# Attention A: the transposes of the probabilities rotate over three PSUM banks, with the waits in `score_a` and `turn_a` and the banks in `evac_pa` reworked

A Trainium2 kernel in raw Bass, reviewed for correctness before it was run.

## The reference

~~~python
import numpy as np
import jax
import jax.numpy as jnp
def _softmax(x, axis=-1):
    return jax.nn.softmax(x, axis=axis)
def _gelu(x):
    return jax.nn.gelu(x, approximate=True)
def _silu(x):
    return jax.nn.silu(x)
def _sigmoid(x):
    return jax.nn.sigmoid(x)
def _layernorm(x, axis=-1, eps=1e-05):
    m = jnp.mean(x, axis=axis, keepdims=True)
    v = jnp.var(x, axis=axis, keepdims=True)
    return (x - m) / jnp.sqrt(v + eps)
def _scatter_add(tgt, idx, src, axis=0):
    return tgt.at[idx].add(src)
def _segment_sum(src, seg, n):
    return jax.ops.segment_sum(src, seg, n)
kernel_name = 'mk_flamingo_gated_d2_seqx_r4_f535c4'
def setup_inputs(seed: int=0):
    np.random.seed(seed)
    _w = jnp.asarray
    def _rec_inputs():
        import jax
        import jax.numpy as jnp
        _rk = jax.random.key(seed)
        x = -0.0003929 + 0.9999 * jax.random.normal(jax.random.fold_in(_rk, 1), (8, 512, 256), jnp.float32)
        _lenS = 512 - jax.random.randint(jax.random.fold_in(_rk, 7), (8,), 0, max(1, 512 // 4) + 1, jnp.int32)
        _lenS2 = 1601 - jax.random.randint(jax.random.fold_in(_rk, 8), (8,), 0, max(1, 1601 // 4) + 1, jnp.int32)
        _ctx_1024P = jax.random.normal(jax.random.fold_in(_rk, 11), (8, 16, 256), jnp.float32)
        _ctx_1024c = jax.random.dirichlet(jax.random.fold_in(_rk, 511), 0.3 * jnp.ones((16,), jnp.float32), (8, 1601))
        _ctx_1024t = jnp.einsum('bsk,bkd->bsd', _ctx_1024c, _ctx_1024P)
        _ctx_1024t = _ctx_1024t * jax.lax.rsqrt(jnp.mean(jnp.square(_ctx_1024t)) + 1e-12) * 0.953939
        ctx_1024 = 2.81802e-05 + 1.00001 * (_ctx_1024t + 0.3 * jax.random.normal(jax.random.fold_in(_rk, 611), (8, 1601, 256), jnp.float32))
        _validS = jnp.arange(512)[None, :] < _lenS[:, None]
        _validS2 = jnp.arange(1601)[None, :] < _lenS2[:, None]
        _causal = jnp.tril(jnp.ones((512, 512), dtype=bool))
        mask_BxSxS2_ff0 = jnp.where(jnp.ones((8, 512, 1601), dtype=bool), 0.0, -1000000000.0).astype(jnp.float32)
        mask_1x1xSxS2_if1 = jnp.where(jnp.ones((1, 1, 512, 1601), dtype=bool), 1, 0).astype(jnp.int32)
        _g = jax.random.normal(jax.random.fold_in(_rk, 9001), (2, 2), jnp.float32)
        _g = jnp.sign(_g) * jnp.maximum(jnp.abs(_g), 1.0) + (_g == 0) * 1.0
        g_xattn = _g[0]
        g_ffn = _g[1]
        return (x, ctx_1024, mask_BxSxS2_ff0, mask_1x1xSxS2_if1, g_xattn, g_ffn)
    x, ctx_1024, mask_BxSxS2_ff0, mask_1x1xSxS2_if1, g_xattn, g_ffn = _rec_inputs()
    def _L0_xattn_setup():
        import jax, jax.numpy as jnp
        import numpy as np
        B, L, J, D_MODEL, N_HIDDEN = (8, 512, 512, 256, 256)
        key = jax.random.key(seed)
        ks = jax.random.split(key, 6)
        scale = 1.0 / np.sqrt(D_MODEL)
        return {'q': jax.random.normal(ks[0], (B, L, D_MODEL), dtype=jnp.float32), 'k': jax.random.normal(ks[1], (B, J, D_MODEL), dtype=jnp.float32), 'v': jax.random.normal(ks[2], (B, J, D_MODEL), dtype=jnp.float32), 'mask': jnp.zeros((B, L, J), dtype=jnp.float32), 'W_q': jax.random.normal(ks[3], (N_HIDDEN, D_MODEL), dtype=jnp.float32) * scale, 'W_k': jax.random.normal(ks[4], (N_HIDDEN, D_MODEL), dtype=jnp.float32) * scale, 'W_v': jax.random.normal(ks[5], (N_HIDDEN, D_MODEL), dtype=jnp.float32) * scale}
    _L0_xattn_all = _L0_xattn_setup()
    _L0_xattn_in = {k: v for k, v in _L0_xattn_all.items() if k in ('W_q', 'W_k', 'W_v')}
    del _L0_xattn_all
    def _L0_ffn_setup():
        import jax, jax.numpy as jnp
        import numpy as np
        N_HEAD = 16
        N_ACTIVE = 4
        D_MODEL = 256
        D_ATTN = 64
        B = 4
        S = 512
        key = jax.random.key(seed)
        ks = jax.random.split(key, 6)
        sc = 1.0 / np.sqrt(D_MODEL).astype(np.float32)
        return {'x': jax.random.normal(ks[0], (B, S, D_MODEL), jnp.float32), 'Wq': jax.random.normal(ks[1], (D_MODEL, N_HEAD * D_ATTN), jnp.float32) * sc, 'bq': jnp.zeros((N_HEAD * D_ATTN,), jnp.float32), 'Wk': jax.random.normal(ks[2], (D_MODEL, N_HEAD * D_ATTN), jnp.float32) * sc, 'bk': jnp.zeros((N_HEAD * D_ATTN,), jnp.float32), 'Wv': jax.random.normal(ks[3], (D_MODEL, N_HEAD * D_ATTN), jnp.float32) * sc, 'bv': jnp.zeros((N_HEAD * D_ATTN,), jnp.float32), 'Wr': jax.random.normal(ks[4], (D_MODEL, N_HEAD), jnp.float32) * sc, 'br': jnp.zeros((N_HEAD,), jnp.float32), 'Wo': jax.random.normal(ks[5], (N_ACTIVE * D_ATTN, D_MODEL), jnp.float32) * (1.0 / np.sqrt(N_ACTIVE * D_ATTN).astype(np.float32)), 'bo': jnp.zeros((D_MODEL,), jnp.float32)}
    _L0_ffn_all = _L0_ffn_setup()
    _L0_ffn_in = {k: v for k, v in _L0_ffn_all.items() if k in ('Wq', 'bq', 'Wk', 'bk', 'Wv', 'bv', 'Wr', 'br', 'Wo', 'bo')}
    del _L0_ffn_all
    def _L1_xattn_setup():
        import jax, jax.numpy as jnp
        import numpy as np
        D_MODEL = 256
        HEADS = 16
        D_K = D_MODEL // HEADS
        key = jax.random.key(seed)
        ks = jax.random.split(key, 12)
        B, S = (4, 512)
        s = 1.0 / np.sqrt(D_MODEL)
        return {'q': jax.random.normal(ks[0], (B, S, D_MODEL), jnp.float32), 'k': jax.random.normal(ks[1], (B, S, D_MODEL), jnp.float32), 'v': jax.random.normal(ks[2], (B, S, D_MODEL), jnp.float32), 'mask': jnp.ones((1, 1, S, S), jnp.int32), 'w_q': jax.random.normal(ks[3], (D_MODEL, D_MODEL), jnp.float32) * s, 'b_q': jnp.zeros((D_MODEL,), jnp.float32), 'w_k': jax.random.normal(ks[4], (D_MODEL, D_MODEL), jnp.float32) * s, 'b_k': jnp.zeros((D_MODEL,), jnp.float32), 'w_v': jax.random.normal(ks[5], (D_MODEL, D_MODEL), jnp.float32) * s, 'b_v': jnp.zeros((D_MODEL,), jnp.float32), 'w_o': jax.random.normal(ks[6], (D_MODEL, D_MODEL), jnp.float32) * s, 'b_o': jnp.zeros((D_MODEL,), jnp.float32)}
    _L1_xattn_all = _L1_xattn_setup()
    _L1_xattn_in = {k: v for k, v in _L1_xattn_all.items() if k in ('w_q', 'b_q', 'w_k', 'b_k', 'w_v', 'b_v', 'w_o', 'b_o')}
    del _L1_xattn_all
    def _L1_ffn_setup():
        import jax, jax.numpy as jnp
        import numpy as np
        D_MODEL = 256
        MLP_DIM = 1024
        N_EXPERTS = 8
        B, T = (4, 256)
        key = jax.random.key(seed)
        ks = jax.random.split(key, 7)
        scale_in = (1.0 / D_MODEL) ** 0.5
        scale_out = (1.0 / MLP_DIM) ** 0.5
        bound_g = (1.0 / D_MODEL) ** 0.5
        w_gate = jax.random.uniform(ks[0], (D_MODEL, N_EXPERTS), minval=-bound_g, maxval=bound_g, dtype=jnp.float32)
        b_gate = jax.random.uniform(ks[1], (N_EXPERTS,), minval=-bound_g, maxval=bound_g, dtype=jnp.float32)
        W1 = jax.random.uniform(ks[2], (N_EXPERTS, D_MODEL, MLP_DIM), minval=-scale_in, maxval=scale_in, dtype=jnp.float32)
        b1 = jnp.zeros((N_EXPERTS, MLP_DIM), dtype=jnp.float32)
        W2 = jax.random.uniform(ks[3], (N_EXPERTS, MLP_DIM, D_MODEL), minval=-scale_out, maxval=scale_out, dtype=jnp.float32)
        b2 = jnp.zeros((N_EXPERTS, D_MODEL), dtype=jnp.float32)
        x = jax.random.normal(ks[4], (B, T, D_MODEL), dtype=jnp.float32)
        return {'x': x, 'w_gate': w_gate, 'b_gate': b_gate, 'W1': W1, 'b1': b1, 'W2': W2, 'b2': b2}
    _L1_ffn_all = _L1_ffn_setup()
    _L1_ffn_in = {k: v for k, v in _L1_ffn_all.items() if k in ('w_gate', 'b_gate', 'W1', 'b1', 'W2', 'b2')}
    del _L1_ffn_all
    return {'x': x, 'ctx_1024': ctx_1024, 'mask_BxSxS2_ff0': mask_BxSxS2_ff0, 'mask_1x1xSxS2_if1': mask_1x1xSxS2_if1, 'g_xattn': g_xattn, 'g_ffn': g_ffn, 'L0_xattn_W_q': _L0_xattn_in['W_q'], 'L0_xattn_W_k': _L0_xattn_in['W_k'], 'L0_xattn_W_v': _L0_xattn_in['W_v'], 'L0_ffn_Wq': _L0_ffn_in['Wq'], 'L0_ffn_bq': _L0_ffn_in['bq'], 'L0_ffn_Wk': _L0_ffn_in['Wk'], 'L0_ffn_bk': _L0_ffn_in['bk'], 'L0_ffn_Wv': _L0_ffn_in['Wv'], 'L0_ffn_bv': _L0_ffn_in['bv'], 'L0_ffn_Wr': _L0_ffn_in['Wr'], 'L0_ffn_br': _L0_ffn_in['br'], 'L0_ffn_Wo': _L0_ffn_in['Wo'], 'L0_ffn_bo': _L0_ffn_in['bo'], 'L1_xattn_w_q': _L1_xattn_in['w_q'], 'L1_xattn_b_q': _L1_xattn_in['b_q'], 'L1_xattn_w_k': _L1_xattn_in['w_k'], 'L1_xattn_b_k': _L1_xattn_in['b_k'], 'L1_xattn_w_v': _L1_xattn_in['w_v'], 'L1_xattn_b_v': _L1_xattn_in['b_v'], 'L1_xattn_w_o': _L1_xattn_in['w_o'], 'L1_xattn_b_o': _L1_xattn_in['b_o'], 'L1_ffn_w_gate': _L1_ffn_in['w_gate'], 'L1_ffn_b_gate': _L1_ffn_in['b_gate'], 'L1_ffn_W1': _L1_ffn_in['W1'], 'L1_ffn_b1': _L1_ffn_in['b1'], 'L1_ffn_W2': _L1_ffn_in['W2'], 'L1_ffn_b2': _L1_ffn_in['b2']}
def reference(x, ctx_1024, mask_BxSxS2_ff0, mask_1x1xSxS2_if1, g_xattn, g_ffn, L0_xattn_W_q, L0_xattn_W_k, L0_xattn_W_v, L0_ffn_Wq, L0_ffn_bq, L0_ffn_Wk, L0_ffn_bk, L0_ffn_Wv, L0_ffn_bv, L0_ffn_Wr, L0_ffn_br, L0_ffn_Wo, L0_ffn_bo, L1_xattn_w_q, L1_xattn_b_q, L1_xattn_w_k, L1_xattn_b_k, L1_xattn_w_v, L1_xattn_b_v, L1_xattn_w_o, L1_xattn_b_o, L1_ffn_w_gate, L1_ffn_b_gate, L1_ffn_W1, L1_ffn_b1, L1_ffn_W2, L1_ffn_b2):
    import jax
    import jax.numpy as jnp
    def _L0_xattn_ref(q, k, v, mask, W_q, W_k, W_v):
        import jax, jax.numpy as jnp
        import numpy as np
        B, L, J, D_MODEL, N_HIDDEN = (8, 512, 512, 256, 256)
        qp = jnp.einsum('bld,hd->blh', q, W_q)
        kp = jnp.einsum('bjd,hd->bjh', k, W_k)
        vp = jnp.einsum('bjd,hd->bjh', v, W_v)
        scores = jnp.einsum('blh,bjh->blj', qp, kp) / jnp.sqrt(jnp.float32(N_HIDDEN)).astype(qp.dtype)
        scores = scores + mask
        attn = jax.nn.softmax(scores, axis=-1)
        return jnp.einsum('blj,bjh->blh', attn, vp)
    def _L0_ffn_ref(x, Wq, bq, Wk, bk, Wv, bv, Wr, br, Wo, bo):
        import jax, jax.numpy as jnp
        import numpy as np
        N_HEAD = 16
        N_ACTIVE = 4
        D_MODEL = 256
        D_ATTN = 64
        B = 4
        S = 512
        b, s, _ = x.shape
        dist = jax.nn.softmax(jnp.mean(x @ Wr + br, axis=1), axis=-1)
        _, idx = jax.lax.top_k(dist, N_ACTIVE)
        idx = jnp.sort(idx, axis=-1)
        def proj(W, bias):
            return (x @ W + bias).reshape(b, s, N_HEAD, D_ATTN).transpose(0, 2, 1, 3)
        Q = proj(Wq, bq)
        K = proj(Wk, bk)
        V = proj(Wv, bv)
        gather = lambda t: jnp.take_along_axis(t, idx[:, :, None, None], axis=1)
        Qs, Ks, Vs = (gather(Q), gather(K), gather(V))
        scale = 1.0 / jnp.sqrt(jnp.asarray(D_ATTN, x.dtype))
        score = jax.nn.softmax(jnp.einsum('bhqd,bhkd->bhqk', Qs, Ks) * scale, axis=-1)
        O = jnp.einsum('bhqk,bhkd->bhqd', score, Vs)
        O = O.transpose(0, 2, 1, 3).reshape(b, s, N_ACTIVE * D_ATTN)
        return O @ Wo + bo
    def _L1_xattn_ref(q, k, v, mask, w_q, b_q, w_k, b_k, w_v, b_v, w_o, b_o):
        import jax, jax.numpy as jnp
        import numpy as np
        D_MODEL = 256
        HEADS = 16
        D_K = D_MODEL // HEADS
        B, S, _ = q.shape
        def split_heads(x):
            return x.reshape(B, -1, HEADS, D_K).transpose(0, 2, 1, 3)
        query = split_heads(q @ w_q.T + b_q)
        key = split_heads(k @ w_k.T + b_k)
        value = split_heads(v @ w_v.T + b_v)
        scores = jnp.einsum('bhqd,bhkd->bhqk', query, key) / np.sqrt(D_K)
        scores = jnp.where(mask == 0, jnp.float32(-1000000000.0), scores)
        attn = jax.nn.softmax(scores, axis=-1)
        x = jnp.einsum('bhqk,bhkd->bhqd', attn, value)
        x = x.transpose(0, 2, 1, 3).reshape(B, S, D_MODEL)
        return x @ w_o.T + b_o
    def _L1_ffn_ref(x, w_gate, b_gate, W1, b1, W2, b2):
        import jax, jax.numpy as jnp
        import numpy as np
        D_MODEL = 256
        MLP_DIM = 1024
        N_EXPERTS = 8
        B, T = (4, 256)
        b, t, d = x.shape
        x_flat = x.reshape(b * t, d)
        logits = x_flat @ w_gate + b_gate
        probs = jax.nn.softmax(logits, axis=-1)
        route_p = jnp.max(probs, axis=-1)
        route_idx = jnp.argmax(probs, axis=-1)
        h = jnp.einsum('nd,edm->enm', x_flat, W1) + b1[:, None, :]
        h = jax.nn.relu(h)
        y = jnp.einsum('enm,emd->end', h, W2) + b2[:, None, :]
        n = b * t
        out = y[route_idx, jnp.arange(n)] * route_p[:, None]
        return out.reshape(b, t, d)
    x = x + jnp.tanh(g_xattn[0]) * _L0_xattn_ref(_layernorm(x, axis=-1), ctx_1024, ctx_1024, mask_BxSxS2_ff0, L0_xattn_W_q, L0_xattn_W_k, L0_xattn_W_v)
    x = x + jnp.tanh(g_ffn[0]) * _L0_ffn_ref(_layernorm(x, axis=-1), L0_ffn_Wq, L0_ffn_bq, L0_ffn_Wk, L0_ffn_bk, L0_ffn_Wv, L0_ffn_bv, L0_ffn_Wr, L0_ffn_br, L0_ffn_Wo, L0_ffn_bo)
    x = x + jnp.tanh(g_xattn[1]) * _L1_xattn_ref(_layernorm(x, axis=-1), ctx_1024, ctx_1024, mask_1x1xSxS2_if1, L1_xattn_w_q, L1_xattn_b_q, L1_xattn_w_k, L1_xattn_b_k, L1_xattn_w_v, L1_xattn_b_v, L1_xattn_w_o, L1_xattn_b_o)
    x = x + jnp.tanh(g_ffn[1]) * _L1_ffn_ref(_layernorm(x, axis=-1), L1_ffn_w_gate, L1_ffn_b_gate, L1_ffn_W1, L1_ffn_b1, L1_ffn_W2, L1_ffn_b2)
    return x
_drawn_inputs = setup_inputs
def setup_inputs(seed=0):
    import zlib
    import numpy as np
    out = dict(_drawn_inputs(seed))
    spreads = {'g_ffn': (-1.0, 0.6),
     'L0_ffn_bq': (0.0, 0.8),
     'L0_ffn_bk': (0.0, 0.8),
     'L0_ffn_bv': (0.0, 0.1),
     'L0_ffn_br': (0.0, 0.1),
     'L0_ffn_bo': (0.0, 0.1),
     'L1_xattn_b_q': (0.0, 0.449),
     'L1_xattn_b_k': (0.0, 0.8),
     'L1_xattn_b_v': (0.0, 0.1),
     'L1_xattn_b_o': (0.0, 0.1),
     'L1_ffn_b1': (0.0, 0.8),
     'L1_ffn_b2': (0.0, 0.454)}
    factors = {'L1_ffn_b_gate': 6.312}
    for name, (base, spread) in spreads.items():
        noise = np.random.default_rng([zlib.crc32(name.encode()), seed]).standard_normal(out[name].shape)
        drawn = base * np.exp(spread * noise) if base else spread * noise
        out[name] = jnp.asarray(drawn.astype(out[name].dtype))
    for name, factor in factors.items():
        out[name] = (out[name] * factor).astype(out[name].dtype)
    return out
~~~

## The kernel before

This version passed the check below.

Parts that the change does not touch are left out, as marked.

~~~python
from contextlib import ExitStack
import numpy as np
import concourse.bass as bass
from concourse import mybir
from concourse.bass import IndirectOffsetOnAxis
F32 = mybir.dt.float32
BF16 = mybir.dt.bfloat16
I32 = mybir.dt.int32
U32 = mybir.dt.uint32
ALU = mybir.AluOpType
ACT = mybir.ActivationFunctionType
AX = mybir.AxisListType
B, S, C, D = 8, 512, 1601, 256
P = 128
QT = S // P
KD = D // P
CT = -(-C // P)
CL = C - (CT - 1) * P
EPS = 1e-5
A_CH = [(0, 512), (512, 512), (1024, 512), (1536, C - 1536)]
M_N = C // 4
M_CH = [(0, M_N), (M_N, M_N), (2 * M_N, M_N), (3 * M_N, C - 3 * M_N)]
NCH = 4
HALF = 2 * M_N
HB, DB, ACTIVE = 16, 64, 4
HC, DC = 16, 16
GH = 4
NG = HC // GH
KPART = ((0, 3), (3, 2), (5, 1))
QPART = (0, 0, 0, 1, 1, 2)
NR = len(QPART)
ROWS = NR * DC
STK = ROWS + 3
NSC = GH * QT * NCH
VP = -(-CT // 2)
UN = CT * GH
NU = NG * UN
RING = 8
NE, FF = 8, 1024
FM = FF // P
TOK = B * S
NT = TOK // P
TS = 256
ET = TOK // TS + NE
MASKED = -float(2.0 ** 100)
MB, F0, F1, F2, SB, VB = (0, 1), 2, 3, 4, (5, 6), 7
MT = (46, 46, 46, 47)
FIRST, LAST = (3, 3, 3, 11), (43, 43, 43, 44)
U_V = list(range(VP))
U_O1, U_O2 = (8, 10), (12, 14)
U_S = [16 + i for i in range(8)] + [31 + i for i in range(8)]
U_T = [23, 24, 25, 26, 27, 28, 29, 30, 38, 39, 40, 41, 43, 45, 46, 48]
U_PV = [50 + i for i in range(10)]
U_XD, U_GATE, U_OA = (53, 56), 58, (62, 63)
U_XB, U_RL = (73, 75), 78
U_K = [67, 76, 80, 84, 160, 163, 166, 169]
U_QB, U_KB, U_VB = (94, 95), (97, 98), (100, 101)
U_SB = [103 + 3 * k + 3 * (k >= 4) for k in range(8)]
U_TB = [U_SB[i // 2] + (4, 6)[i % 2] for i in range(16)]
U_PVB, U_OB, U_XC, U_QC = (120, 135), (137, 138), (148, 150), (152, 153)
U_XA, U_QG = (180, 183), (187, 190)
class Ticks:
    def __init__(self, sem):
        self.sem, self.base, self.n = sem, 0, 0
    def tick(self):
        self.n += 1
        return self.sem, 1
    def now(self):
        return self.base + self.n
def rows(c):
    return P if c < CT - 1 else CL
def chunks(g, v):
    first, last = FIRST[g], LAST[g]
    upto = [min(max(-(-NSC * (w - first + 1) // (last - first + 1)), 0), NSC) for w in (v - 1, v)]
    return range(*upto)
def chunk(i):
    half, r = i // (NSC // 2), i % (NSC // 2)
    return r // (QT * 2), r // 2 % QT, 2 * half + r % 2
def s_bank(g, v):
    return SB[((UN + 1) * g + v + (v >= MT[g])) % 2]
def norms(b):
    return (4 * b + 2 + (b < B - 1), 4 * b + 4, 4 * b + 5, 4 * b + 6)
def past(engine, signal, n):
    if not isinstance(n, int) or n > 0:
        engine.wait_ge(signal, n)
def flamingo(nc, a):
    ctx_stack = ExitStack()
    with ctx_stack:
        def sem(name):
            return ctx_stack.enter_context(nc.semaphore(name))
        def sb(name, shape, dt):
            return ctx_stack.enter_context(nc.sbuf_tensor(name, shape, dt))
        PS = ctx_stack.enter_context(nc.psum_tensor("PS", [P, 8, 512], F32))
        ident = sb("ident", [P, P], F32)
        identb = sb("identb", [P, P], BF16)
        gA = sb("gA", [P, KD, D], F32)
        wvA = sb("wvA", [P, KD, D], F32)
        woB = sb("woB", [P, KD, D], F32)
        wrB = sb("wrB", [P, KD, HB], F32)
        brB = sb("brB", [1, HB], F32)
        wqC = sb("wqC", [P, KD, D], F32)
        wkC = sb("wkC", [P, KD, D], F32)
        wvC = sb("wvC", [P, KD, D], F32)
        woC = sb("woC", [P, KD, D], F32)
        bqC = sb("bqC", [P, KD], F32)
        bkC = sb("bkC", [P, KD], F32)
        bvC = sb("bvC", [P, D], F32)
        boB = sb("boB", [P, D], F32)
        boC = sb("boC", [P, D], F32)
        wgD = sb("wgD", [P, KD, NE], F32)
        bgD = sb("bgD", [P, NE], F32)
        tg = sb("tg", [P, 4], F32)
        mhalf = sb("mhalf", [P, QT], F32)
        mflag = sb("mflag", [P, 2], I32)
        expert = sb("expert", [P, NT], F32)
        weight = sb("weight", [P, NT], F32)
        bs = sb("bs", [P, 2, 3], F32)
        st = sb("st", [P, QT, 6], F32)
        mv = sb("mv", [P, QT, 2], F32)
        vpe = sb("vpe", [P, QT], F32)
        rstd = sb("rstd", [P, QT], F32)
        small = sb("small", [P, 64], F32)
        mxA, nmA, rsA, rcA = (small[:, 0:4], small[:, 4:8], small[:, 8:12], small[:, 12:16])
        msum = small[:, 16:18]
        rt = sb("rt", [1, 8, HB], F32)
        rti = sb("rti", [1, 2, 8], U32)
        nmB = sb("nmB", [P, ACTIVE * QT], F32)
        rsB = sb("rsB", [P, ACTIVE * QT], F32)
# ... lines 129 to 139 left out
        def carve(region, size):
            at = [0]
            def take(dims, dt, parts=P):
                n = int(np.prod(dims)) * (4 if dt in (F32, I32, U32) else 2)
                words = -(-n // 4)
                ap = region[0:parts, at[0]:at[0] + words]
# ... lines 146 to 152 left out
                if len(dims) > 1:
                    ap = ap.rearrange(f"p ({' '.join(names)}) -> p {' '.join(names)}",
                                      **{k: v for k, v in zip(names, dims)})
                return ap
            return take
        R_AB = 10882
        R = 47536
# ... lines 160 to 162 left out
        eA = [take([C], F32) for _ in range(2)]
        ptA = take([CT, S], F32)
        qgA = take([KD, S], F32)
        otA = qgA
# ... lines 167 to 177 left out
        qs = [take([GH, S], BF16) for _ in range(3)]
        mraw = regC[:, 0:CT * S].bitcast(I32).rearrange("p (c q) -> p c q", c=CT)
        pr = [take([S], F32) for _ in range(RING)]
        zeros = regC[:, 2 * (GH * C // 2) + 3 * (GH * S // 2):][:, 0:8 * D]
        maskT = take([CT, S], BF16)
        xin = take([QT, D], F32)
        xw = take([QT, D], F32)
        xc = take([QT, D], F32)
        xn = take([QT, D], F32)
        xT = take([KD, S], F32)
        ctxN = take([CT, D], F32)
        ctxT = take([KD, C], F32)
        vc = take([CT, HC, DC + 1], F32)
        oc = take([S], F32)
        ao = take([QT, D], F32)
# ... lines 193 to 228 left out
        dramK = nc.dram_tensor("dramK", (B, HC, 3 * DC, C), BF16, kind="Internal").ap()
        dramQ = nc.dram_tensor("dramQ", (B, HC, ROWS, S), BF16, kind="Internal").ap()
        dramX = nc.dram_tensor("dramX", (B, P, QT, D), F32, kind="Internal").ap()
        dramN = nc.dram_tensor("dramN", (B, P, QT, D), F32, kind="Internal").ap()
        dramS = nc.dram_tensor("dramS", (ET * TS, D), F32, kind="Internal").ap()
        dramY = nc.dram_tensor("dramY", (ET * TS, D), F32, kind="Internal").ap()
# ... lines 235 to 242 left out
        v_var, g_rstd, v_xn, pe_xT, a_xT = (sem(n) for n in ("v_var", "g_rstd", "v_xn", "pe_xT", "a_xT"))
        pe_qg, a_qg, pe_sA, v_ttr, v_nmA, a_expA, pe_ptA, a_ptA, pe_otA, a_otA, v_rcA, pe_oA, v_oA = (
            sem(n) for n in ("pe_qg", "a_qg", "pe_sA", "v_ttr", "v_nmA", "a_expA", "pe_ptA", "a_ptA", "pe_otA",
                             "a_otA", "v_rcA", "pe_oA", "v_oA"))
        v_ms, pe_rl, v_rm, a_re, v_idx, pe_kp, a_kh, v_kr, g_ks, g_xb = (
# ... lines 248 to 268 left out
        NW = 17
        block = ctx_stack.enter_context(nc.Block())
        @block.sync
        def _(sp):
# ... lines 273 to 302 left out
            def load_k(n, g, half):
                c0, c1 = (0, HALF) if half == 0 else (HALF, C)
                for i in range(2):
                    sp.wait_ge(kd_stored[i], 48 * (4 * n + 2 * (g // 2) + half + 1))
# ... lines 307 to 344 left out
            def iteration(b):
                n, ab, o = b + 1, b < B - 1, b > 0
                for u in range(NU):
                    g, v = u // UN, u % UN
                    if v == 0:
                        past(sp, pe_st, NU * b + u)
                        if g < NG - 1:
                            load_k(b, g + 1, 1)
# ... lines 353 to 356 left out
                    if v == 30 and (g < NG - 2 or ab):
                        sp.wait_ge(pe_st, NU * b + u - 2)
                        if g < NG - 2:
                            load_k(b, g + 2, 0)
                        else:
                            load_k(n, g + 2 - NG, 0)
                    if v == MT[g] + 1 and (g < NG - 1 or ab):
                        if g < NG - 1:
                            copy_m(b, g + 1)
                        else:
                            copy_m(n, 0)
                    fill(u, n, ab, o, norms(b)[0])
            sp.wait_ge(ld["ctxT"], 16)
            sp.dma_start(mraw[:, 0:CT - 1, :],
                         a["C_maskT"][0:(CT - 1) * P, :].rearrange("(c p) q -> p c q", p=P)).then_inc(ld["mT"], 16)
            sp.dma_start(mraw[0:CL, CT - 1, :], a["C_maskT"][(CT - 1) * P:C, :]).then_inc(ld["mT"], 16)
            sp.wait_ge(g_set, 4)
            for i in range(ET * TS // (P * 8)):
# ... lines 375 to 438 left out
        def _(pool):
# ... lines 440 to 446 left out
            def load_ctx(n):
                src = a["ctx"][bass.ds(n, 1)].rearrange("o c n -> (o c) n")
                pool.dma_start(ctxN[:, 0:CT - 1, :], src[0:(CT - 1) * P, :].rearrange("(c p) n -> p c n", p=P)
                               ).then_inc(ld["ctxN"], 16)
                pool.dma_start(ctxN[0:CL, CT - 1, :], src[(CT - 1) * P:C, :]).then_inc(ld["ctxN"], 16)
            def load_ctxT(n):
                pool.dma_start(ctxT, a["ctxT"][bass.ds(n, 1)].rearrange("o (k p) c -> p (o k) c", p=P)
# ... lines 454 to 522 left out
            def iteration(b):
                n, ab, o = b + 1, b < B - 1, b > 0
                LD, LB, LC, LA = norms(b)
# ... lines 526 to 540 left out
                                              bass.bass_isa.ReduceOp.max).then_inc(g_set, 1)
                next_loads(u, 0)
            for b in range(B):
                iteration(b)
            for u in range(NU):
                fill(u, B + 1, False, True, 0, 0, 0, 4 * B - 1)
            pool.wait_ge(pe_oC, 2 * B)
            pool.wait_ge(v_gd, B)
            pool.memset(lt, 1.0).then_inc(g_set, 1)
            pool.memset(onesD, 1.0).then_inc(g_set, 1)
            pool.wait_ge(g_set, 10)
            pool.affine_select(out=lt, in_=lt, compare_op=ALU.is_gt, fill=0.0, base=0,
                               pattern=[[1, P]], channel_multiplier=-1).then_inc(g_set, 1)
            for ramp, n in ((iota_e, NE), (iota_k, NE * 2), (iota_t, ET)):
                pool.iota(ramp, pattern=[[1, n]], base=0, channel_multiplier=0,
                          allow_small_or_imprecise_dtypes=True).then_inc(g_set, 1)
            pool.wait_ge(big_loaded, 16)
            pool.wait_ge(v_slot, 1)
            pool.wait_ge(s_zeroed, 16 * (ET * TS // (P * 8)))
            for t in range(NT):
                pool.indirect_dma_start(out=dramS, out_offset=IndirectOffsetOnAxis(ap=slot[:, t:t + 1], axis=0),
                                        in_=big[:, t, :], in_offset=None).then_inc(scattered, 16)
            pool.wait_ge(scattered, 16 * NT)
            for par in range(2):
                pool.wait_ge(ys_stored[par], 16 * (ET // 2))
            for t in range(NT):
                pool.indirect_dma_start(out=big[:, t, :], out_offset=None, in_=dramY,
                                        in_offset=IndirectOffsetOnAxis(ap=slot[:, t:t + 1], axis=0)
                                        ).then_inc(gathered[t // QT], 16)
        @block.scalar
        def _(act):
            act.wait_ge(ld["w"], 16 * NW)
            act.activation(tg[:], tg[:], ACT.Tanh).then_inc(a_set, 1)
            def evac_xT(L, k):
                act.wait_ge(pe_xT, 2 * L + k + 1)
                act.activation(xT[:, k, :], PS[:, F2, :], ACT.Copy).then_inc(a_xT, 1)
            def exp_a(n, t):
                act.wait_ge(v_nmA, QT * n + t + 1)
                act.activation(eA[t % 2], eA[t % 2], ACT.Exp, bias=nmA[:, t:t + 1],
                               accum_out=rsA[:, t:t + 1]).then_inc(a_expA, 1)
            def evac_pa(n, i):
                t, j = i // 4, i % 4
                act.wait_ge(pe_ptA, 16 * n + i + 1)
                if j < 3:
                    act.activation(ptA[:, 4 * j:4 * j + 4, t * P:(t + 1) * P],
                                   PS[:, F2, :].rearrange("p (c q) -> p c q", c=4), ACT.Copy).then_inc(a_ptA, 1)
                else:
                    act.activation(ptA[0:CL, CT - 1, t * P:(t + 1) * P], PS[0:CL, F2, 0:P],
                                   ACT.Copy).then_inc(a_ptA, 1)
            def high_k(n, u):
                w = M_CH[u % NCH][1]
                act.wait_ge(pe_kp, 8 * n + u + 1)
                past(act, kd_stored[u % 2], 48 * (4 * n + u // 2))
                act.activation(kp[u % 2][:, 0, 0:w], PS[:, (F0, F1)[u % 2], 0:w], ACT.Identity,
                               bias=bkC[:, u // NCH:u // NCH + 1]).then_inc(a_kh, 1)
            def exp_b(n, k):
                for h in range(2):
                    i = 2 * k + h
                    act.wait_ge(v_nmB, 16 * n + i + 1)
                    past(act, pe_tB, 16 * n + i - 3)
                    act.activation(pB[i % 4], PS[:, (F0, F1)[h], :], ACT.Exp, bias=nmB[:, i:i + 1],
                                   accum_out=rsB[:, i:i + 1]).then_inc(a_expB, 1)
            def evac_pb(n, i):
                p, t, h = i // 8, i // 2 % QT, i % 2
                act.wait_ge(pe_tB, 16 * n + i + 1)
                if p:
                    act.wait_ge(pe_pvB, 2 * n + 1)
                act.activation(ptB[h][:, :, t * P:(t + 1) * P], PS[:, F2, :].rearrange("p (k q) -> p k q", k=QT),
                               ACT.Copy).then_inc(a_ptB, 1)
            def evac_qg(n, k):
                act.wait_ge(pe_qg, 2 * n + k + 1)
                act.activation(qgA[:, k, :], PS[:, (F0, F1)[k], :], ACT.Copy).then_inc(a_qg, 1)
            def fill(u, n, ab, o, LA, LB, LC, LD):
                if n < B - 1:
                    for k in range(KD):
                        if u == U_XA[k] + 1:
                            evac_xT(LA, k)
                        if u == U_QG[k] + 1:
                            evac_qg(n + 1, k)
                if ab:
                    for k in range(KD):
                        if u == U_PV[5 * k + 4] + 1:
                            act.wait_ge(pe_otA, 2 * n + k + 1)
                            act.activation(otA[:, k, :], PS[:, (F0, F1)[k], :], ACT.Copy).then_inc(a_otA, 1)
                        if u == U_XB[k] + 1:
                            evac_xT(LB, k)
                        if u == U_KB[k] + 1:
                            act.wait_ge(pe_kB, 2 * n + k + 1)
                            act.activation(kB[:, k, :], PS[:, (F0, F1)[k], :], ACT.Identity,
                                           bias=bs[:, k, 1:2]).then_inc(a_kB, 1)
                        if u == U_VB[k] + 1:
                            act.wait_ge(pe_vB, 2 * n + k + 1)
                            act.activation(vB[:, 2 * k:2 * k + 2, :].rearrange("p t n -> p (t n)"),
                                           PS[:, (F0, F1)[k], :], ACT.Copy).then_inc(a_vB, 1)
                        if u == U_XC[k] + 1:
                            evac_xT(LC, k)
# ... lines 637 to 655 left out
                    if u == U_QC[1] + 2:
                        act.wait_ge(v_tq, 2 * n + 2)
                        act.activation(qp[:, 0, :, :], tq, ACT.Copy).then_inc(a_qh, 1)
                if o:
                    for k in range(KD):
                        if u == U_O1[k] + 1:
                            act.wait_ge(pe_aT, 2 * (n - 2) + k + 1)
                            act.activation(aoT[:, k, :], PS[:, F2, :], ACT.Copy).then_inc(a_aT, 1)
                        if u == U_XD[k] + 1:
                            evac_xT(LD, k)
# ... lines 666 to 668 left out
            def copy_rows(bb, g, bank):
                act.wait_ge(pe_mT, NG * bb + g + 1)
                act.activation(mrow[:], PS[0:3 * GH, bank, 0:S // 2].bitcast(BF16), ACT.Copy).then_inc(a_mrow, 1)
            def evac_v(b, i):
                act.wait_ge(pe_vp, VP * b + i + 1)
                past(act, pe_pv, UN * b)
                bank = (F0, F1)[i % 2]
                if 2 * i + 1 < CT:
                    out = vc[:, 2 * i:2 * i + 2, :, 0:DC]
                    src = PS[:, bank, :].rearrange("p (c h d) -> p c h d", c=2, h=HC)
                else:
                    out = vc[0:CL, 2 * i, :, 0:DC]
                    src = PS[0:CL, bank, 0:D].rearrange("p (h d) -> p h d", h=HC)
                act.activation(out, src, ACT.Copy).then_inc(a_vp, 1)
            def evac_o(bb, g):
                act.wait_ge(pe_pv, UN * bb + CT * (g + 1))
                act.activation(oc, PS[:, VB, :], ACT.Copy).then_inc(a_oc, 1)
            def iteration(b):
                n, ab, o = b + 1, b < B - 1, b > 0
                LD, LB, LC, LA = norms(b)
                for u in range(NU):
                    g, v = u // UN, u % UN
                    if v == MT[g] and (g < NG - 1 or ab):
                        if g < NG - 1:
                            copy_rows(b, g + 1, SB[((UN + 1) * g + MT[g]) % 2])
                        else:
                            copy_rows(n, 0, SB[((UN + 1) * g + MT[g]) % 2])
                    r = rows(v // GH)
                    act.wait_ge(pe_st, NU * b + u + 1)
                    past(act, pe_pv, UN * b + (u - RING) // GH + 1)
                    act.activation(pr[u % RING][0:r, :], PS[0:r, s_bank(g, v), :], ACT.Exp).then_inc(a_expC, 1)
                    if v == 2:
# ... lines 701 to 717 left out
            for u in range(NU):
                fill(u, B + 1, False, True, 0, 0, 0, 4 * B - 1)
            def hidden(j, par, k):
                act.wait_ge(w_loaded[par], 64 * (k + 1))
                for m in range(FM):
                    act.wait_ge(pe_h, 4 * j + m // 2 + 1)
                    act.activation(hT[:, m, :], PS[:, 2 + m // 2, m % 2 * TS:(m % 2 + 1) * TS], ACT.Relu,
                                   bias=b1[par][:, m:m + 1]).then_inc(a_h, 1)
            with act.Fori(0, ET // 2) as jj:
                for par in range(2):
                    hidden(2 * jj + par, par, jj)
        @block.tensor
        def _(pe):
            mm, tr = nc.tensor.matmul, nc.tensor.transpose
            FB = (F0, F1)
            pe.wait_ge(ld["a"], 16)
            for m in range(KD):
                for k in range(KD):
                    last = mm(PS[:, m, 0:D], qgA[:, k, m * P:(m + 1) * P], qgA[:, k, D:2 * D],
                              start=k == 0, stop=k == KD - 1)
                last.then_inc(pe_set, 1)
            pe.wait_ge(g_set, 7)
            pe.wait_ge(v_set, 3)
            pe.wait_ge(ld["w"], 16 * NW)
            def turn_x(L, k):
                pe.wait_ge(v_xn, 4 * L + 4)
                past(pe, a_xT, 2 * L + k)
                for t in range(QT):
                    last = tr(PS[:, F2, t * P:(t + 1) * P], xn[:, t, k * P:(k + 1) * P], ident[:])
                last.then_inc(pe_xT, 1)
            def project_qg(n, LA, m):
                pe.wait_ge(a_xT, 2 * LA + 2)
                past(pe, v_kr, 8 * n)
                for k in range(KD):
                    last = mm(PS[:, FB[m], :], gA[:, k, m * P:(m + 1) * P], xT[:, k, :],
                              start=k == 0, stop=k == KD - 1)
                last.then_inc(pe_qg, 1)
            def score_a(n, i):
                t, (c0, w) = i // 4, A_CH[i % 4]
                if i < 2:
                    pe.wait_ge(a_qg, 2 * n + 2)
                    past(pe, a_vp, VP * n)
                    pe.wait_ge(ld["ctxT"], 16 * (n + 1))
                else:
                    pe.wait_ge(v_ttr, 16 * n + i - 1)
                for k in range(KD):
                    last = mm(PS[:, FB[i % 2], 0:w], qgA[:, k, t * P:(t + 1) * P], ctxT[:, k, c0:c0 + w],
                              start=k == 0, stop=k == KD - 1)
                last.then_inc(pe_sA, 1)
            def turn_a(n, i):
                t, j = i // 4, i % 4
                if j == 0:
                    pe.wait_ge(a_expA, QT * n + t + 1)
                past(pe, a_ptA, 16 * n + i)
                for c in range(4 * j, min(4 * j + 4, CT)):
                    last = tr(PS[0:rows(c), F2, c % 4 * P:(c % 4 + 1) * P],
                              eA[t % 2][:, c * P:c * P + rows(c)], ident[:])
                last.then_inc(pe_ptA, 1)
            def weigh_a(n, i):
                m, j = i // 5, i % 5
                if j == 0:
                    pe.wait_ge(a_ptA, 16 * n + 16)
                    pe.wait_ge(ld["ctxN"], 32 * (n + 1))
                    pe.wait_ge(v_ttr, 16 * n + 16)
                for c in range(3 * j, min(3 * j + 3, CT)):
                    r = rows(c)
                    last = mm(PS[:, FB[m], :], ctxN[0:r, c, m * P:(m + 1) * P], ptA[0:r, c, :],
                              start=c == 0, stop=c == CT - 1)
                if j == 4:
                    last.then_inc(pe_otA, 1)
            def out_a(n, j):
                pe.wait_ge(a_otA, 2 * n + 2)
                for t in (2 * j, 2 * j + 1):
                    for k in range(KD):
                        last = mm(PS[:, FB[j], t % 2 * D:(t % 2 + 1) * D], otA[:, k, t * P:(t + 1) * P], wvA[:, k, :],
                                  start=k == 0, stop=k == KD - 1)
                last.then_inc(pe_oA, 1)
            def project_k(n, u):
                m, (c0, w) = u // NCH, M_CH[u % NCH]
                if u < 2:
                    pe.wait_ge(v_oA, QT * n + 2 * u + 2)
                elif u in (NCH, NCH + 1):
                    pe.wait_ge(v_tq, 2 * n + u - NCH + 1)
                else:
                    pe.wait_ge(v_kr, 8 * n + u - 1)
                for k in range(KD):
                    last = mm(PS[:, FB[u % 2], 0:w], wkC[:, k, m * P:(m + 1) * P], ctxT[:, k, c0:c0 + w],
                              start=k == 0, stop=k == KD - 1)
                last.then_inc(pe_kp, 1)
            def route(n, LB):
                pe.wait_ge(v_ms, n + 1)
                pe.wait_ge(a_xT, 2 * LB + 2)
                for k in range(KD):
                    last = mm(PS[0:1, F2, 0:HB], msum[:, k:k + 1], wrB[:, k, :], start=k == 0, stop=k == KD - 1)
                last.then_inc(pe_rl, 1)
            def project_b(n, m, which):
                if which == 0:
                    if m == 0:
                        pe.wait_ge(ld["ws"], 128 * (n + 1))
                        pe.wait_ge(v_kr, 8 * n + NCH)
                    for k in range(KD):
# ... lines 819 to 821 left out
                elif which == 1:
# ... lines 823 to 826 left out
                    last.then_inc(pe_kB, 1)
                else:
                    pe.wait_ge(a_kB, 2 * n + m + 1)
                    for t in (2 * m, 2 * m + 1):
# ... lines 831 to 834 left out
            def score_b(n, k):
                p, t = k // QT, k % QT
                if k == 0:
                    pe.wait_ge(a_vB, 2 * n + 2)
                else:
                    pe.wait_ge(a_expB, 16 * n + 2 * k)
                for h in range(2):
                    mm(PS[:, FB[h], :], qB[DB * h:DB * (h + 1), p, t * P:(t + 1) * P], kB[DB * h:DB * (h + 1), p, :],
                       start=True, stop=True).then_inc(pe_sB, 1)
            def turn_b(n, i):
# ... lines 845 to 849 left out
                for k in range(QT):
                    last = tr(PS[:, F2, k * P:(k + 1) * P], pB[i % 4][:, k * P:(k + 1) * P], ident[:])
                last.then_inc(pe_tB, 1)
            def weigh_b(n, p):
                pe.wait_ge(a_ptB, 16 * n + 8 * (p + 1))
                for k in range(QT):
                    for h in range(2):
                        last = mm(PS[DB * h:DB * (h + 1), F2, :], vB[:, k, (2 * p + h) * DB:(2 * p + h + 1) * DB],
                                  ptB[h][:, k, :], start=k == 0, stop=k == QT - 1)
                last.then_inc(pe_pvB, 1)
# ... lines 860 to 873 left out
            def turn_o(e, LD, k):
                if k == 0:
                    pe.wait_ge(g_ab, e + 1)
                    pe.wait_ge(a_xT, 2 * LD)
                else:
                    pe.wait_ge(a_aT, 2 * e + 1)
                for t in range(QT):
                    last = tr(PS[:, F2, t * P:(t + 1) * P], ao[:, t, k * P:(k + 1) * P], ident[:])
                last.then_inc(pe_aT, 1)
            def out_c(e, j):
                if j == 0:
                    pe.wait_ge(a_aT, 2 * e + 2)
                else:
                    pe.wait_ge(v_oC, QT * e + 2)
                for t in (2 * j, 2 * j + 1):
                    for k in range(KD):
                        last = mm(PS[:, F2, t % 2 * D:(t % 2 + 1) * D], aoT[:, k, t * P:(t + 1) * P], woC[:, k, :],
                                  start=k == 0, stop=k == KD - 1)
                last.then_inc(pe_oC, 1)
            def gate(LD):
                pe.wait_ge(a_xT, 2 * LD + 2)
                for t in range(QT):
                    for k in range(KD):
                        last = mm(PS[:, F2, t * NE:(t + 1) * NE], xT[:, k, t * P:(t + 1) * P], wgD[:, k, :],
                                  start=k == 0, stop=k == KD - 1)
                last.then_inc(pe_gate, 1)
            def fill(u, n, ab, o, LA, LB, LC, LD):
# ... lines 901 to 906 left out
                if ab:
                    for k in range(KD):
                        if u == U_OA[k]:
                            out_a(n, k)
                        if u == U_XB[k]:
                            if o:
                                pe.wait_ge(v_lg, n - 1)
                            else:
                                pe.wait_ge(a_ptA, 16 * n + 16)
                            turn_x(LB, k)
                        if u == U_QB[k]:
# ... lines 918 to 950 left out
                if o:
                    for k in range(KD):
# ... lines 953 to 956 left out
                        if u == U_XD[k]:
                            if ab and k == 0:
                                pe.wait_ge(a_ptA, 16 * n + 16)
                            turn_x(LD, k)
                    if u == U_GATE:
                        gate(LD)
            def project_v(b, i):
# ... lines 964 to 967 left out
                elif i >= 2:
                    pe.wait_ge(a_vp, VP * b + i - 1)
                for c in range(2 * i, min(2 * i + 2, CT)):
                    for k in range(KD):
                        last = mm(PS[0:rows(c), FB[i % 2], c % 2 * D:(c % 2 + 1) * D],
                                  ctxT[:, k, c * P:c * P + rows(c)], wvC[:, k, :],
                                  start=k == 0, stop=k == KD - 1)
                last.then_inc(pe_vp, 1)
            def scores_c(bb, g, i, with_mask):
# ... lines 977 to 980 left out
                if i == NSC // 2:
                    pe.wait_ge(ks_hi[g % 2], 16 * len(KPART) * (2 * bb + g // 2 + 1))
                past(pe, v_mx, NG * NSC * bb + NSC * g + i - 1)
                c0, w = M_CH[j]
                bank = MB[i % 2]
                last = mm(PS[:, bank, 0:w], qs[(NG * bb + g) % 3][0:ROWS, h, t * P:(t + 1) * P],
                          ks[g % 2][0:ROWS, h, c0:c0 + w], start=True, stop=True)
                if with_mask:
                    for c in range(c0 // P, -(-(c0 + w) // P)):
                        lo, hi = max(c0 - c * P, 0), min(c0 + w - c * P, rows(c))
                        last = mm(PS[:, bank, c * P + lo - c0:c * P + hi - c0],
                                  maskT[0:rows(c), c, t * P:(t + 1) * P], identb[0:rows(c), lo:hi],
                                  start=False, stop=True, skip_group_check=True)
                last.then_inc(pe_sC, 1)
            def transpose_m(bb, g, bank):
                pe.wait_ge(v_np, NG * bb + g + 1)
                for t in range(QT):
                    last = tr(PS[0:3 * GH, bank, t * P // 2:(t + 1) * P // 2].bitcast(BF16),
                              npt[:, t, :, :].rearrange("p r h -> p (r h)"), identb[:])
                last.then_inc(pe_mT, 1)
            def scores_t(b, g, v, ab, with_mask):
                c, h = v // GH, v % GH
                r, U = rows(c), NU * b + UN * g + v
                if v == 0:
                    pe.wait_ge(m_loaded, 16 * (NG * b + g + 1))
# ... lines 1006 to 1008 left out
                elif v == MT[g] + 1 and (g < NG - 1 or ab):
                    pe.wait_ge(a_mrow, NG * b + g + 2)
                else:
                    past(pe, a_expC, U - 1)
                bank = s_bank(g, v)
                last = mm(PS[0:r, bank, :], ks[g % 2][0:STK, h, c * P:c * P + r], qs[(NG * b + g) % 3][0:STK, h, :],
# ... lines 1015 to 1018 left out
            def values_c(bb, g, c):
                if c == 0:
                    past(pe, v_ao, NG * bb + g)
                if g == 0 and c % 2 == 0:
                    pe.wait_ge(a_vp, VP * bb + c // 2 + 1)
                pe.wait_ge(a_expC, NU * bb + UN * g + GH * (c + 1))
                r = rows(c)
                for h in range(GH):
                    last = mm(PS[32 * h:32 * h + DC + 1, VB, :], vc[0:r, c, g * GH + h, :],
                              pr[(UN * g + GH * c + h) % RING][0:r, :], start=c == 0, stop=c == CT - 1)
                last.then_inc(pe_pv, 1)
            def transpose_o(bb, g):
                pe.wait_ge(a_oc, NG * bb + g + 1)
                for t in range(QT):
                    last = tr(PS[:, VB, t * P:(t + 1) * P], oc[:, t * P:(t + 1) * P], ident[:])
                last.then_inc(pe_oT, 1)
            def iteration(b, with_mask):
                n, ab, o = b + 1, b < B - 1, b > 0
                LD, LB, LC, LA = norms(b)
                for u in range(NU):
                    g, v = u // UN, u % UN
                    ahead = chunks(g, v) if g < NG - 1 or ab else ()
                    nb, ng = (b, g + 1) if g < NG - 1 else (n, 0)
                    if v == MT[g] and (g < NG - 1 or ab):
                        pe.wait_ge(a_expC, NU * b + u - 1)
# ... lines 1044 to 1047 left out
                    if v == 2 and g:
                        values_c(b, g - 1, CT - 1)
                    elif v == 2 and o:
                        values_c(b - 1, NG - 1, CT - 1)
# ... lines 1052 to 1133 left out
        def _(dve):
# ... lines 1135 to 1173 left out
            def add_mask(n, i):
# ... lines 1175 to 1180 left out
                v.tensor_tensor_reduce(out=eA[t % 2][:, c0:c0 + w], in0=PS[:, (F0, F1)[i % 2], 0:w],
                                       in1=eA[t % 2][:, c0:c0 + w], scale=1.0, scalar=-3.0e38,
                                       op0=ALU.add, op1=ALU.max,
                                       accum_out=mxA[:, i % 4:i % 4 + 1]).then_inc(v_ttr, 1)
                if i % 4 == 3:
                    dve.wait_ge(v_ttr, 16 * n + i + 1)
                    v.tensor_reduce(nmA[:, t:t + 1], mxA, AX.X, ALU.max, negate=True).then_inc(v_nmA, 1)
            def scale_a(n):
# ... lines 1189 to 1296 left out
            def fill(u, n, ab, o, LA, LB, LC, LD):
                if n < B - 1:
                    norm_x(u, n + 1, LA)
                if ab:
# ... lines 1301 to 1329 left out
                    for m in range(2):
# ... lines 1331 to 1334 left out
                        if u == U_PVB[m] + 1:
                            dve.wait_ge(pe_pvB, 2 * n + m + 1)
                            v.tensor_scalar(oB[:, m, :], PS[:, F2, :], bs[:, m, 2:3], None, ALU.add).then_inc(v_otB, 1)
                        if u == U_OB[m] + 1:
                            residual_b(n, m)
# ... lines 1340 to 1401 left out
            def heads_out(bb, g):
# ... lines 1403 to 1406 left out
                for t in range(QT):
                    ins = v.tensor_tensor(
                        ao[:, t, g * GH * DC:(g + 1) * GH * DC].rearrange("p (h d) -> p h d", h=GH),
                        src[:, t, :, 0:DC], rcC[:, t, :].unsqueeze(2).broadcast_to([P, GH, DC]), ALU.mult)
                    ins.then_inc(*own.tick()) if t < QT - 1 else ins.then_inc(v_ao, 1)
            def iteration(b):
                n, ab, o = b + 1, b < B - 1, b > 0
                LD, LB, LC, LA = norms(b)
# ... lines 1415 to 1514 left out
def kernel(**inputs):
# ... lines 1516 to 1556 left out
    for name, x in arrays.items():
        x = np.ascontiguousarray(x)
        feeds[f"in_{name}"] = x
        aps[name] = nc.dram_tensor(f"in_{name}", x.shape, mybir.dt.from_np(x.dtype), kind="ExternalInput").ap()
    aps["out"] = nc.dram_tensor("out", (B, S, D), F32, kind="ExternalOutput").ap()
# ... lines 1562 to 1565 left out
~~~

## The change

In the first cross-attention, every transposed block of probabilities went through the single PSUM bank `F2`, so each `turn_a` had to wait for ScalarE to empty the block before it. The change adds `t_bank(i)`, which rotates the eight blocks of a pair of query tiles over `F2`, `F0` and `F1`. `F0` and `F1` are idle between the two rounds of score matmuls. `turn_a` may then run up to three blocks ahead of `evac_pa`, and new waits hand `F0` and `F1` from scores to transposes and back.

~~~diff
--- before.py
+++ after.py
@@ -79,8 +79,10 @@
 def s_bank(g, v):
     return SB[((UN + 1) * g + v + (v >= MT[g])) % 2]
 def norms(b):
     return (4 * b + 2 + (b < B - 1), 4 * b + 4, 4 * b + 5, 4 * b + 6)
+def t_bank(i):
+    return (F2, F0, F1)[i % 8 % 3]
 def past(engine, signal, n):
     if not isinstance(n, int) or n > 0:
         engine.wait_ge(signal, n)
 def flamingo(nc, a):
@@ -582,11 +584,11 @@
                 t, j = i // 4, i % 4
                 act.wait_ge(pe_ptA, 16 * n + i + 1)
                 if j < 3:
                     act.activation(ptA[:, 4 * j:4 * j + 4, t * P:(t + 1) * P],
-                                   PS[:, F2, :].rearrange("p (c q) -> p c q", c=4), ACT.Copy).then_inc(a_ptA, 1)
+                                   PS[:, t_bank(i), :].rearrange("p (c q) -> p c q", c=4), ACT.Copy).then_inc(a_ptA, 1)
                 else:
-                    act.activation(ptA[0:CL, CT - 1, t * P:(t + 1) * P], PS[0:CL, F2, 0:P],
+                    act.activation(ptA[0:CL, CT - 1, t * P:(t + 1) * P], PS[0:CL, t_bank(i), 0:P],
                                    ACT.Copy).then_inc(a_ptA, 1)
             def high_k(n, u):
                 w = M_CH[u % NCH][1]
                 act.wait_ge(pe_kp, 8 * n + u + 1)
@@ -759,19 +761,26 @@
                     past(pe, a_vp, VP * n)
                     pe.wait_ge(ld["ctxT"], 16 * (n + 1))
                 else:
                     pe.wait_ge(v_ttr, 16 * n + i - 1)
+                if i in (8, 9):
+                    pe.wait_ge(a_ptA, 16 * n + i - 1)
                 for k in range(KD):
                     last = mm(PS[:, FB[i % 2], 0:w], qgA[:, k, t * P:(t + 1) * P], ctxT[:, k, c0:c0 + w],
                               start=k == 0, stop=k == KD - 1)
                 last.then_inc(pe_sA, 1)
             def turn_a(n, i):
                 t, j = i // 4, i % 4
                 if j == 0:
                     pe.wait_ge(a_expA, QT * n + t + 1)
-                past(pe, a_ptA, 16 * n + i)
+                if i % 8 < 3:
+                    past(pe, a_ptA, 16 * n + i // 8 * 8)
+                    if i % 8:
+                        pe.wait_ge(v_ttr, 16 * n + 8 * (i // 8 + 1))
+                else:
+                    pe.wait_ge(a_ptA, 16 * n + i - 2)
                 for c in range(4 * j, min(4 * j + 4, CT)):
-                    last = tr(PS[0:rows(c), F2, c % 4 * P:(c % 4 + 1) * P],
+                    last = tr(PS[0:rows(c), t_bank(i), c % 4 * P:(c % 4 + 1) * P],
                               eA[t % 2][:, c * P:c * P + rows(c)], ident[:])
                 last.then_inc(pe_ptA, 1)
             def weigh_a(n, i):
                 m, j = i // 5, i % 5
~~~

## The check

The check is the build for the chip, then a run in the instruction-level simulator with its race detector on. The run must end, and the outputs must be finite and agree with the reference within bounds. The ways it can end:

A. it passes
B. a data race: two accesses to the same memory (SBUF, PSUM or DRAM) that nothing orders, a PSUM bank conflict among them
C. a semaphore race: a wait that different increments can meet, or an increment or clear that is not ordered with a wait and can change what the wait sees
D. deadlock or hang: instructions wait on each other for ever, whether the build finds the cycle, the simulator stops, or the run times out
E. NaN or inf turns up in an output or on the way
F. wrong values: finite, but they differ from the reference by more than the check allows
G. a read of memory that was never written or still holds another tile's data, or an access out of bounds
H. the build refuses the kernel: no space, an operand or instruction that the hardware rules do not allow, or a check of the builder such as low-precision accumulation
I. the chip stops the program with an error

## The review, before the run

**Order of use per batch.** `U_S` puts scores 0..7 at u = 16..23 and scores 8..15 at u = 31..38. `U_T` puts turns 0..7 at u = 23..30 and turns 8..15 at u = 38..48. `F0` and `F1` therefore change hands three times: scores to turns, turns to scores, scores to turns. The weighing matmuls follow at u = 50.

**Bank map.** `(F2, F0, F1)[i % 8 % 3]` gives for i = 0..7: F2, F0, F1, F2, F0, F1, F2, F0. The last turn of a round in F0 is 7, in F1 it is 5, in F2 it is 6. The writer and reader both call `t_bank(i)`, so they agree on the bank.

**Scores to turns: safe.** Turns 1 and 2 (and 9 and 10) wait for `v_ttr` at `16 * n + 8 * (i // 8 + 1)`. All eight scores of the round have then been read by VectorE. Turn 0 keeps its old waits and its old bank, F2.

**Inside a round: safe.** For `i % 8 >= 3` the wait is `a_ptA >= 16 * n + i - 2`. Since `evac_pa(i)` brings the count to `16 * n + i + 1`, this means block i-3 is out, which is the last block in the same bank.

**Round two: safe.** Turn 8 waits for `a_ptA >= 16 * n + 8`, which frees F2 from block 6 and F0 from block 7.

**Turns to scores: least trusted.** `score_a(n, 8)` writes `FB[8 % 2]`, which is F0, over all 128 partitions and 512 columns.
- F0's last reader is `evac_pa(n, 7)`, which reads `PS[0:CL, t_bank(i), 0:P]` and finishes with `a_ptA` = 16n + 8.
- The new wait is `pe.wait_ge(a_ptA, 16 * n + i - 1)`. With i = 8 that is 16n + 7, which proves only blocks 0..6 are out.
- Score 9 waits for 16n + 8, yet its bank F1 was last used by turn 5 and needs only 16n + 6. The stronger wait arrives one matmul group too late.

**Whether another wait closes the gap.**
- `v_ttr >= 16 * n + 7` concerns VectorE reading score 6.
- The score matmul at step 31 waits for `a_expC` through `past(pe, a_expC, U - 1)`. That covers the exponentials up to step 29.
- ScalarE can run `evac_pa(7)` only after turn 7 of step 30, and the visible ScalarE fills trail by one step. The exponential of step 29 precedes it.
- `values_c` also waits on older exponentials.
- `scores_c` waits on `v_mx` from VectorE, and no visible VectorE work there depends on block 7.
- PE's program order puts turn 7 before score 8, but says nothing about ScalarE's read between them.

So a TensorE write and a ScalarE read of the same bytes in bank F0, partitions 0..64, are unordered. This holds for every batch that goes through A, starting with the first. The Trainium skill's PSUM page says that two engines on one bank and quadrant at once collide and that reads can return wrong data. The old code kept transposes out of F0, so scores 8 and 9 needed no such wait.

**Later users: safe.** `weigh_a` waits for `a_ptA` 16n + 16 before F0 and F1 are rewritten. `turn_x` in F2 has its own guard at 16n + 16.

**Deadlock.** Turn 1 at u = 24 waits for the reduction of score 7, issued at u = 23 and presumably handled by VectorE at u = 24. This hangs only if VectorE first needs something PE issues later in that step. The order of the omitted lines is not visible, so a small doubt stays.

**Counts, shapes and values.** No increments are added or removed. Shapes, dtypes and `start` flags are unchanged. The short block 3 of each tile writes and reads the same `CL` rows. If ScalarE wins every time, the values are right, so a race detector should speak before any comparison.

Chances: A 4, B 88, C 1, D 4, E 0.5, F 1.5, G 0.5, H 0.3, I 0.2.

Forecast: B.

## The result

The version failed with a data race.

~~~text
PsumBankConflict: PSUM bank conflict (core 0): PE WRITE(PS) and the earlier Activation READ(PS) both use PSUM bank 2, partitions 0-31, and nothing orders them: the earlier instruction is Activation instruction #15 and engine PE is only synchronized with Activation instructions through #14. Two engines may not access one 2048-byte PSUM bank within the same 32-partition quadrant at the same time, reads included and whether or not their bytes overlap (here partitions 0-64 on Activation and 0-127 on PE): the bank is one single-ported RAM per partition and the hardware does not arbitrate. On trn2 the NEFF runs to completion and NRT reports TRAINIUM_NC_ERROR_TYPE_PSUM_COLLISION (NRT_EXEC_COMPLETED_WITH_ERR, code 1004), a colliding read can return corrupted data and a colliding Activation or DVE write is mostly dropped; measured for every pairing of a PE write, an Activation read or write and a DVE read or write in one block, clean across quadrants and across banks. Order the two with a semaphore wait, or put them on different banks. (neuron-cc's scheduler fences such pairs, in a pass concourse does not run; Tile serializes the accesses to each PSUM bank.)
Prior Instruction I-2641 : ACT Activation wait:S[pe_ptA]>=8 out=[dt.float32@reg_set+9474:[[47536, 65], [1, 128]]] in=[dt.float32@PS_set+1024:[[4096, 65], [1, 128]], 0, 1, 0] func=ActivationFunctionType.Copy  update:S[a_ptA]++1
Current Instruction I-9592 :  PE Matmult wait:S[a_ptA]>=7 out=[dt.float32@PS_set+1024:[[4096, 128], [1, 512]]] in=[dt.float32@reg_set+36230:[[47536, 128], [1, 512]], dt.float32@reg_set+10114:[[47536, 128], [1, 128]]] start_tensor_calc=True stop_tensor_calc=False tile_size=(128, 128) tile_position=(0, 0) 
~~~

## The repair

A later version passed the same check. Against the failing version:

~~~diff
--- before.py
+++ after.py
@@ -756,20 +756,20 @@
                 last.then_inc(pe_qg, 1)
             def score_a(n, i):
                 t, (c0, w) = i // 4, A_CH[i % 4]
                 if i < 2:
                     pe.wait_ge(a_qg, 2 * n + 2)
                     past(pe, a_vp, VP * n)
                     pe.wait_ge(ld["ctxT"], 16 * (n + 1))
                 else:
                     pe.wait_ge(v_ttr, 16 * n + i - 1)
-                if i in (8, 9):
-                    pe.wait_ge(a_ptA, 16 * n + i - 1)
+                if i == 8:
+                    pe.wait_ge(a_ptA, 16 * n + 8)
                 for k in range(KD):
                     last = mm(PS[:, FB[i % 2], 0:w], qgA[:, k, t * P:(t + 1) * P], ctxT[:, k, c0:c0 + w],
                               start=k == 0, stop=k == KD - 1)
                 last.then_inc(pe_sA, 1)
             def turn_a(n, i):
                 t, j = i // 4, i % 4
                 if j == 0:
                     pe.wait_ge(a_expA, QT * n + t + 1)
                 if i % 8 < 3:
~~~

## Why

**The fault.** The change lets blocks of probabilities pass through `F0` and `F1`, which `score_a` also uses. By `t_bank`, `(F2, F0, F1)[i % 8 % 3]`, block 7 of a pair of query tiles lies in `F0`. `score_a(n, 8)` writes `FB[8 % 2]`, which is `F0` too. The last access to `F0` before it should therefore be `evac_pa(n, 7)`.

`evac_pa(n, i)` raises `a_ptA` to 16n + i + 1, so block 7 is out only at 16n + 8. The new line waits for less:

`pe.wait_ge(a_ptA, 16 * n + i - 1)`

With i = 8 this is 16n + 7, which proves only blocks 0 to 6.

The expression `i - 1` fits a bank whose previous user has index i - 2, as in the `v_ttr` line above it. Here the previous user of `F0` is turn 7, that is i - 1, and the count needed is 16n + i. For score 9 the bank is `F1`, last used by turn 5. It needs 16n + 6 and gets 16n + 8, more than enough.

**How the message arises.** The read waits for `pe_ptA` >= 8, which in `evac_pa` is 16n + i + 1 with n = 0, i = 7. Its 65 partitions and 128 columns are `CL` and `P`. The write waits for `a_ptA` >= 7, which is score 8 of n = 0, and it is the first of the two `k` matmuls (start true, stop false). Both lie at `PS_set+1024`, which is 2 * 512, bank 2, `F0`.

1. Turn 7 raises `pe_ptA` to 8.
2. `evac_pa(0, 6)` raises `a_ptA` to 7, and PE may begin score 8.
3. `evac_pa(0, 7)` is the next ScalarE access, and nothing makes PE wait for it.

That matches "synchronized with Activation instructions through #14" against a read that is #15. The other wait of score 8, `v_ttr` at 16n + 7, adds nothing. Turns 1 and 2 already waited for 16n + 8, and it concerns VectorE only.

**The repair.** The line that cures is `pe.wait_ge(a_ptA, 16 * n + 8)` for i = 8. PE now starts score 8 only after the copy that last reads `F0` has completed. This is a true ordering and no silencing of the check. It also covers `F1`, since 16n + 8 implies blocks 0 to 7 are out.

Narrowing `if i in (8, 9)` to `if i == 8` has no part in the cure. Score 9 follows score 8 in PE's stream and asked for the same count, so its own wait was redundant. A version that raised only the value at i = 8 and kept the wait at i = 9 should serve as well (not run).

`t_bank`, the banks in `evac_pa` and the waits in `turn_a` stay as they were, and the repaired version passes with them.

**Not settled.** The message names one pair, in n = 0. `iteration` starts at n = 1, so n = 0 is issued by lines left out. Whether the later batches would also have been reported is not shown. No visible wait there orders `score_a(n, 8)` after `evac_pa(n, 7)`, but some lines of those steps are missing.

## On a chip

Yes, it can do harm on a chip. The Trainium skill's PSUM page says the hardware does not arbitrate a TensorE write against a ScalarE read in one bank and quadrant: the run ends with status 1004 and the read can return wrong data. By the code, score 8 also overwrites the very columns that `evac_pa(n, 7)` still has to copy; how often the timing would hit was not run.

## The review in hindsight

The review was right in letter, place and pair. The step that decided it was to find the last user of each bank separately and compare counts: "With i = 8 that is 16n + 7, which proves only blocks 0..6 are out." It then saw that score 9 had a wait strong enough for both banks, placed too late, and it looked for another wait that might close the gap before it concluded.

One flaw is real but did not matter. The search for other orderings was made at "step 31", with `a_expC` and the exponentials of the main loop. The reported trip is n = 0, which `iteration` never reaches because it sets `n` to b + 1. So "This holds for every batch that goes through A, starting with the first" rested in part on steady-state steps and was carried over to a trip issued in lines not printed. The arithmetic inside `t_bank`, `score_a` and `evac_pa` holds for n = 0 too and shows that their own waits do not order the pair; that no line left out orders it in n = 0 is known only from the message.

The doubt kept under deadlock, about turn 1 waiting for the reduction of score 7, proved empty: the repaired version keeps that wait and passes.

## What to carry to other kernels

When a change lets two kinds of work share PSUM banks in rotation, write down for each hand-over the last access, read or write, that each other engine makes to that very bank and the count its completion brings, and compare that with the wait. An expression such as `i - 1` that fits a rotation of two need not fit where the rotations meet, and one formula can be too weak for one index and too strong for the next. A sufficient wait on a later instruction of the same engine does not protect the earlier one.
